# A change to a kernel

A Trainium2 kernel in Tile. Each change is traced through the code before it is run; then its result is given, and at the end why.

## The inputs

From the reference program:

~~~python
kernel_name = 'mk_conv_preact_d4_conv_nchw192_7a8d68'
~~~

The reference program's inputs, by name, type and shape:

~~~text
x: float32 [16, 192, 32, 32]
L0_conv_ln_w: float32 [192]
L0_conv_ln_b: float32 [192]
L0_conv_w_up: float32 [192, 768]
L0_conv_b_up: float32 [768]
L0_conv_conv_k: float32 [384, 4]
L0_conv_conv_b: float32 [384]
L0_conv_w_q: float32 [384, 384]
L0_conv_w_k: float32 [384, 384]
L0_conv_w_i: float32 [1152, 12]
L0_conv_b_i: float32 [12]
L0_conv_w_f: float32 [1152, 12]
L0_conv_b_f: float32 [12]
L0_conv_skip: float32 [384]
L0_conv_mh_w: float32 [384]
L0_conv_mh_b: float32 [384]
L0_conv_w_down: float32 [384, 192]
L0_conv_b_down: float32 [192]
L0_conv_w_lin: float32 [192, 192]
L0_conv_b_lin: float32 [192]
L0_conv_conv2_w: float32 [192, 192, 3, 3]
L0_conv_conv2_b: float32 [192]
L0_conv_bn_g: float32 [192]
L0_conv_bn_b: float32 [192]
L1_conv_preproj_w: float32 [6, 32]
L1_conv_preproj_b: float32 [6]
L1_conv_enc_w: float32 [2, 6, 3]
L1_conv_q_w: float32 [2, 6, 3]
L1_conv_k_w: float32 [2, 6, 3]
L1_conv_q_proj_w: float32 [4, 6]
L1_conv_q_proj_b: float32 [4]
L1_conv_k_proj_w: float32 [4, 6]
L1_conv_k_proj_b: float32 [4]
L1_conv_ln_gamma: float32 [4]
L1_conv_ln_beta: float32 [4]
L1_conv_raw_tau: float32 []
L1_conv_attn_gate: float32 []
L2_conv_w_off: float32 [18, 192, 3, 3]
L2_conv_b_off: float32 [18]
L2_conv_w_def: float32 [192, 1, 3, 3]
L3_conv_w_in: float32 [510, 192, 1, 1]
L3_conv_w_dw: float32 [1020, 1, 3, 3]
L3_conv_fft_w: float32 [510, 1, 1, 2, 2]
L3_conv_w_out: float32 [192, 510, 1, 1]
~~~

## The kernel

This version passes the check below. Parts that the changes do not touch are left out, as marked.

~~~python
import math
from contextlib import ExitStack
from types import SimpleNamespace
import numpy as np
import concourse.bass as bass
import concourse.tile as tile
from concourse import mybir
F32 = mybir.dt.float32
I32 = mybir.dt.int32
BF16 = mybir.dt.bfloat16
AF = mybir.ActivationFunctionType
ALU = mybir.AluOpType
AX = mybir.AxisListType
PSUM = bass.MemoryType.PSUM
ACT = {mybir.EngineType.Activation}
DRAM = bass.MemoryType.DRAM
HW = 1024
HS = 512
def groupstats(nc, pool, mm, cn, x):
    st = pool.tile([96, 2, 2, 6], F32, tag="gnst", name="gnst")
    mv = pool.tile([96, 2, 2], F32, tag="gnmv", name="gnmv")
    for k in range(2):
# ... lines 23 to 29 left out
    gm = pool.tile([96, 2], F32, tag="gngm", name="gngm")
    nc.vector.tensor_copy(gm, pg[:96, 0:2])
    dd = pool.tile([96, 2], F32, tag="gndd", name="gndd")
# ... lines 33 to 36 left out
    pv = mm("pgv")
    nc.tensor.matmul(pv[:96, 0:2], cn.g6, dd, start=True, stop=True)
    yield 1.5
    rs = pool.tile([96, 2], F32, tag="gnrs", name="gnrs")
    nc.scalar.activation(rs, pv[:96, 0:2], AF.Ln, bias=cn.eps5[:96])
    nc.scalar.activation(rs, rs, AF.Exp, scale=-0.5)
    return gm, rs
def groupnorm(nc, pool, mm, cn, x, out):
    gm, rs = yield from groupstats(nc, pool, mm, cn, x)
    nm = pool.tile([96, 2], F32, tag="gnnm", name="gnnm")
    nc.vector.scalar_tensor_tensor(nm, gm, -1.0, rs, ALU.mult, ALU.mult)
    yield 1.5
    for k in range(2):
        xk = x[k] if len(out[k].shape) == 2 else x[k].rearrange("p (r w) -> p r w", w=32)
        nc.scalar.activation(out[k], xk, AF.Identity, bias=nm[:, k:k + 1], scale=rs[:, k:k + 1])
# ... lines 52 to 54 left out
def const_cols(nc, pool, cn, vals):
    t = pool.tile([128, len(vals)], F32, name="constcols")
    for j, (name, v) in enumerate(vals):
        nc.vector.memset(t[:, j:j + 1], v)
        setattr(cn, name, t[:, j:j + 1])
def load(nc, pool, ap, name, eng=None):
    t = pool.tile(list(ap.shape), F32, name=name)
    (eng or nc.sync).dma_start(t, ap)
    return t
def beside(tc, calls):
    first = calls[0]()
    for call in calls[1:]:
        with tc.high_priority():
            ins = call()
        tc.add_manual_dep(ins.ins, first.ins.name,
                          mybir.DependencyInfo(mybir.DependencyClass.NoSync, mybir.DependencyReason.DATA))
def weave(streams):
    streams = [[s[2] if len(s) > 2 else 0.0, s[1], s[0]] for s in streams]
    while streams:
        s = min(streams, key=lambda s: s[0])
        try:
            s[0] += next(s[2]) / s[1]
        except StopIteration:
            streams.remove(s)
def phase_a(tc, d, ydram, stats, cn, nb):
    nc = tc.nc
    with ExitStack() as ctx:
        wp = ctx.enter_context(tc.tile_pool(name="a_w", bufs=1))
        pp = ctx.enter_context(tc.tile_pool(name="a_ps", bufs=3, space=PSUM))
        slots = {"pconv": ("cv", 1), "pdown": ("dz", 1), "pz": ("dz", 1)}
        slots.update({n: ("ch", 2) for n in ("pvt", "pkt", "pinter", "pdc", "pintra", "ph")})
        def mm(name):
            tag, bufs = slots.get(name, ("mm", 2))
            return pp.tile([128, 512], F32, tag=tag, name=name, bufs=bufs)
        se = pp.tile([128, 2, 2, 256], F32, tag="se", name="se", bufs=1)
        dp = ctx.enter_context(tc.tile_pool(name="a_d", bufs=1, space=DRAM))
        gd = dp.tile([2 * nb, 4, 12, 128], F32, name="gd")
        qp = ctx.enter_context(tc.tile_pool(name="a_q", bufs=1))
        sctx = ctx.enter_context(ExitStack())
        sp = sctx.enter_context(tc.tile_pool(name="a_s", bufs=1))
# ... lines 95 to 97 left out
        wq = wp.tile([128, 3, 384], F32, name="wq")
        nc.sync.dma_start(wq, d["w_q"].rearrange("(k p) n -> p k n", p=128))
        wk = wp.tile([128, 3, 384], F32, name="wk")
        nc.sync.dma_start(wk, d["w_k"].rearrange("(k p) n -> p k n", p=128))
        wqk = sp.tile([128, 6, 44], F32, name="wqk")
        nc.sync.dma_start(wqk, d["w_if"][0:768].rearrange("(k p) n -> p k n", p=128))
        wif = wp.tile([128, 3, 44], F32, name="wif")
        nc.sync.dma_start(wif, d["w_if"][768:1152].rearrange("(k p) n -> p k n", p=128))
        bif = load(nc, wp, d["b_if"], "bif")
        wdown = wp.tile([128, 3, 256], F32, name="wdown")
        nc.sync.dma_start(wdown, d["w_down"].rearrange("(k p) n -> p k n", p=128))
        wlin = load(nc, wp, d["w_lin"], "wlin")
        wc2 = wp.tile([128, 5, 4, 192], F32, name="wc2")
        for j, dx in ((0, 0), (3, 2), (1, 1)):
# ... lines 112 to 114 left out
        exp12 = wp.tile([128, 384], F32, name="exp12")
# ... lines 116 to 118 left out
        ones1 = wp.tile([12, 128], F32, name="ones1")
        nc.vector.memset(ones1, 1.0)
        ones2 = wp.tile([128, 2, 128], F32, name="ones2")
        nc.vector.memset(ones2[:, 0, :], 1.0 / 192.0)
        nc.vector.memset(ones2[:, 1, :], 1.0 / 384.0)
        def c192(n):
            return v192[:, :, V192[n]]
        def c128(n, j):
            o = V128[n] + j
            return v128[:, o:o + 1]
        bup = wp.tile([128, 6], F32, name="bup")
# ... lines 130 to 135 left out
        wup2 = wp.tile([128, 2, 768], F32, name="wup2")
# ... lines 137 to 140 left out
        wqT = sp.tile([128, 3, 384], F32, name="wqT")
        nc.sync.dma_start(wqT, d["w_qT"].rearrange("(k p) n -> p k n", p=128))
        wkT = sp.tile([128, 3, 384], F32, name="wkT")
        nc.sync.dma_start(wkT, d["w_kT"].rearrange("(k p) n -> p k n", p=128))
        wg = wp.tile([128, 3, 44], F32, name="wg")
# ... lines 146 to 160 left out
        p1 = ctx.enter_context(tc.tile_pool(name="a_1", bufs=1))
        p2 = ctx.enter_context(tc.tile_pool(name="a_2", bufs=2))
        def t512(name):
            return p2.tile([128, HS], F32, tag="t512", name=name, bufs=4)
        v33_ = []
        for i in range(2):
            t = p1.tile([128, 12, 33], F32, name=f"v33{i}")
            nc.vector.memset(t[:, :, 32:33], 1.0)
            v33_.append(t)
        w12 = p1.tile([76, 512], F32, name="w12")
        nc.vector.memset(w12, 0.0)
        fc = p1.tile([128, 4], F32, name="fc")
        nc.vector.memset(fc, 0.0)
        qbd = p1.tile([128, 3, 2, 128], F32, name="qbd")
        nc.gpsimd.memset(qbd, 0.0)
        yraw_ = [p1.tile([128, 2, 16, 34], F32, name=f"yraw{i}") for i in range(2)]
        for t in yraw_:
            nc.gpsimd.memset(t, 0.0)
        yt = p1.tile([128, 4, 2, 34, 16], F32, name="yt")
        nc.gpsimd.memset(yt, 0.0)
        bn0 = p1.tile([128, nb, 2, 6], F32, name="bn0")
        bn1 = p1.tile([128, nb, 6], F32, name="bn1")
        cst = p1.tile([128, 3, 132], F32, name="cst")
        SC = 32.0 ** -0.5
        tables = "natural_log_exp_and_others"
        nc.scalar.preload_act_table_set(tables)
        def silu(*aps):
            with tc.manual_schedule(engines=ACT):
                nc.scalar.preload_act_table_set("silu_and_others")
                for ap in aps:
                    nc.scalar.activation(ap, ap, AF.Silu)
                nc.scalar.preload_act_table_set(tables)
        xs = [None] * nb
        prev = SimpleNamespace(xin=None, mc=None)
        def norm192(x):
            st = p2.tile([128, 2, 2, 6], F32, tag="gnst", name="gnst")
            mv = p2.tile([128, 2, 2], F32, tag="gnmv", name="gnmv")
# ... lines 198 to 201 left out
            def groups(name, v):
                p = mm(name)
                for k in range(2):
                    for j in range(2):
                        nc.tensor.matmul(p[:, k:k + 1], g192[:, j, k, :], v[:, j:j + 1],
                                         start=(j == 0), stop=(j == 1))
                return p[:, 0:2]
            gm = p2.tile([128, 2], F32, tag="gngm", name="gngm")
            nc.vector.tensor_copy(gm, groups("pgn", mv[:, :, 0]))
            dd = p2.tile([128, 2], F32, tag="gndd", name="gndd")
# ... lines 212 to 214 left out
            rs = p2.tile([128, 2], F32, tag="gnrs", name="gnrs")
# ... lines 216 to 220 left out
        def both(name, w, c0, x):
            p = [mm(name) for _ in range(2)]
            for i in range(2):
                nc.tensor.matmul(p[i], w[:, 0, c0 + i * 128:c0 + (i + 1) * 128], x[:, 0, :], start=True, stop=False)
            beside(tc, [lambda i=i, r=slice(i * 64, i * 64 + 64): nc.tensor.matmul(
                p[i], w[r, 1, c0 + i * 128:c0 + (i + 1) * 128], x[r, 1, :], start=False, stop=True)
                for i in range(2)])
            return p
        def one(name, w, c0, x):
            p = mm(name)
            for k in range(2):
                nc.tensor.matmul(p, w[:, k, c0:c0 + 128], x[:, k, :], start=(k == 0), stop=(k == 1))
            return p
        def front(n, o):
            b, hf = n // 2, n % 2
            if hf == 0:
                x = p1.tile([128, 2, HW], F32, tag="x", name="x")
# ... lines 238 to 248 left out
            hn = p2.tile([128, 2, HS], F32, tag="hn", name="hn")
# ... lines 250 to 260 left out
            xin = p2.tile([128, 3, 3 + HS], F32, tag="xin", name="xin")
# ... lines 262 to 266 left out
            xa = p2.tile([128, 3, HS], F32, tag="xa", name="xa")
# ... lines 268 to 279 left out
            lin = p2.tile([128, 2, HS], F32, tag="lin", name="lin")
# ... lines 281 to 289 left out
            gt = p1.tile([44, HS], F32, tag="gt", name="gt")
# ... lines 291 to 293 left out
            gi = p1.tile([12, HS], F32, tag="gi", name="gi")
            nc.vector.tensor_copy(gi, gt[32:44, :])
            gf = gt[0:12, :]
            lf = p1.tile([12, HS], F32, tag="lf", name="lf")
# ... lines 298 to 301 left out
            m_ = p1.tile([12, 1 + HS], F32, tag="m", name="m")
# ... lines 303 to 307 left out
            mc = p2.tile([12, 1], F32, tag="mc", name="mc")
# ... lines 309 to 320 left out
            wt = p1.tile([12, 4, 128], F32, tag="lf", name="wt")
# ... lines 322 to 325 left out
            mch = p1.tile([12, 4], F32, tag="mch", name="mch")
# ... lines 327 to 331 left out
            qT = p2.tile([128, 3, HS], F32, tag="qT", name="qT")
            kT = p2.tile([128, 3, HS], F32, tag="kT", name="kT")
            for ct in range(3):
# ... lines 335 to 346 left out
                if ct == 1:
# ... lines 348 to 350 left out
                    wtm = p2.tile([128, 4, 76], F32, tag="wtm", name="wtm")
# ... lines 352 to 356 left out
                    fcb = p2.tile([128, 3, 4], F32, tag="fcb", name="fcb")
# ... lines 358 to 363 left out
        def quotients(c, num, ho):
            cs = slice(c * 128, (c + 1) * 128)
            den = p2.tile([128, 12], F32, tag="den", name="den")
# ... lines 367 to 369 left out
            mu = p2.tile([128, 12], F32, tag="mu", name="mu")
            nc.vector.tensor_reduce(mu, num[:, :, 0:32], AX.X, ALU.add)
            nc.vector.tensor_scalar_mul(mu, mu, 1.0 / 32.0)
            hc = p2.tile([128, 12, 32], F32, tag="hc", name="hc")
# ... lines 374 to 378 left out
            vr = p2.tile([128, 12], F32, tag="vr", name="vr")
# ... lines 380 to 417 left out
        def chunks(n, o):
# ... lines 419 to 422 left out
            for c in range(4):
                cs = slice(c * 128, (c + 1) * 128)
                v33 = v33_[c % 2]
                dm = p2.tile([128, 12, 128], F32, tag="dm", name="dm")
# ... lines 427 to 437 left out
                kw = p1.tile([128, 12, 32], F32, tag="kw", name="kw")
# ... lines 439 to 447 left out
                num = p2.tile([128, 12, 33], F32, tag="num", name="num")
# ... lines 449 to 453 left out
                if not (hf == 1 and c == 3):
# ... lines 455 to 460 left out
                    dc = p1.tile([128, 3, 132], F32, tag="dc", name="dc")
# ... lines 462 to 467 left out
                for ct in range(3):
# ... lines 469 to 474 left out
                    pt = p2.tile([128, 512], F32, tag="pt", name="pt")
# ... lines 476 to 487 left out
                if c == 1:
                    sz = p1.tile([128, 3, HS], F32, tag="sz", name="sz")
# ... lines 490 to 496 left out
            late.todo = output(n, o, last, sz)
        def conv(b):
            taps = [(0, 0), (0, 1), (0, 2), (1, 0), (1, 2)]
            assert late.made == b + 1
            for m in range(2):
                rows = 32 if m == 0 else 16
                n = rows * 16
                if m == 0:
                    yo = [t512("yo") for _ in range(2)]
                else:
                    both = t512("yo")
                    yo = [both[:, 0:n], both[:, n:2 * n]]
                for j in (1, 2, 0, 3):
                    pc = mm("pconv")[:, 0:n]
                    for i, (part, dy) in enumerate(taps):
                        if m == 0:
                            nc.tensor.matmul(pc, wc2[:, i, j, 0:128], yt[:, j, part, dy:dy + 32, :],
                                             start=(i == 0), stop=(i == 4))
                        else:
                            beside(tc, [lambda hf=hf: nc.tensor.matmul(
                                pc[hf * 64:hf * 64 + 64], wc2[:, i, j, 128:192],
                                yt[:, j, part, hf * 16 + dy:hf * 16 + dy + 16, :],
                                start=(i == 0), stop=(i == 4)) for hf in range(2)])
                    if j == 1:
                        c1 = t512("c1")[:, 0:n]
                        nc.scalar.activation(c1, pc, AF.Identity, bias=c192("conv2_b")[:, m:m + 1])
                    elif j == 2:
                        nc.vector.tensor_tensor(yo[0], c1, pc, ALU.add)
                        nc.vector.tensor_tensor(yo[1], c1, pc, ALU.subtract)
                    else:
                        o_ = yo[0 if j == 0 else 1]
                        nc.vector.tensor_tensor(o_, o_, pc, ALU.add if j == 0 else ALU.subtract)
                    yield 4.4 if m == 0 else 2.6
                if m == 0:
                    for i in range(2):
                        nc.vector.bn_stats(bn0[:, b, i, :], yo[i])
                        nc.sync.dma_start(ydram[b, 0:128, i, :], yo[i])
                else:
                    nc.vector.bn_stats(bn1[:, b, :], both)
                    for hf in range(2):
                        nc.sync.dma_start(ydram[b, 128:192, :, hf * 256:hf * 256 + 256],
                                          both[hf * 64:hf * 64 + 64].rearrange("p (i n) -> p i n", i=2))
            late.convolved = b + 1
            yield 1.0
        late = SimpleNamespace(todo=[7.2], made=0, convolved=0)
        os_ = [SimpleNamespace() for _ in range(2 * nb)]
        def fronts():
            for n in range(2 * nb):
                yield from front(n, os_[n])
        def recurrences():
            for n in range(2 * nb):
                yield from chunks(n, os_[n])
            yield 3.0
            yield from late.todo
        def convolutions():
            for b in range(nb):
                yield from conv(b)
# ... lines 554 to 558 left out
RV = {"preproj_b": (0, 6), "gamma": (6, 4), "beta": (10, 4), "raw_tau": (14, 1), "gate": (15, 1), "ang": (16, 108)}
def angle_sin(nc, pool, out, v, n, name):
    vi = pool.tile([64, n], I32, name=name + "_i")
    vf = pool.tile([64, n], F32, name=name + "_f")
    nc.vector.tensor_copy(vi, v)
    nc.vector.tensor_copy(vf, vi)
    r = pool.tile([64, n], F32, name=name + "_r")
# ... lines 566 to 573 left out
def circuits(nc, d, cn, p1, p2):
    coef = p2.tile([64, 6, 36], F32, name="q_coef")
    gp, gq, gr, gu, nq, nr = (coef[:, i, :] for i in range(6))
    def gates():
        ang = p1.tile([64, 108], F32, name="ang")
        o, n = RV["ang"]
        nc.sync.dma_start(ang, d["rowvec"][0:1, o:o + n].partition_broadcast(64).rearrange("q o n -> q (o n)"))
        s = p1.tile([64, 108], F32, name="q_s")
        c = p1.tile([64, 108], F32, name="q_c")
        v = p1.tile([64, 108], F32, name="q_v")
        nc.vector.tensor_scalar_mul(v, ang, 0.25 / math.pi)
        angle_sin(nc, p1, s, v, 108, "qs")
        v2 = p1.tile([64, 108], F32, name="q_v2")
# ... lines 587 to 590 left out
        sx, sy, sz = (sv[:, :, a] for a in range(3))
        cx, cy, cz = (cv[:, :, a] for a in range(3))
        def prod(a, b_, name):
            t = p1.tile([64, 36], F32, name=name)
            nc.vector.tensor_mul(t, a, b_)
            return t
# ... lines 597 to 614 left out
    def fresh(tag="q_st"):
        return p2.tile([64, 3, 64], F32, tag=tag, name="qst", bufs=2)
    def gate(st, i, g):
        hi, lo = 1 << i, 32 >> i
        sc_ = slice(g, g + 1)
        def half(x, b_, comp):
            w = x.rearrange("p c (h b l) -> p (c h) b l", h=hi, b=2)
            return w[:, comp * hi:(comp + 2) * hi, b_, :]
        new = fresh()
        tmp = p2.tile([64, 2, 64], F32, tag="q_tmp", name="qtmp", bufs=1)
# ... lines 625 to 638 left out
        new = fresh()
        if j == i + 1:
            def part(x, c_, t_):
                return x.rearrange("p k (h c t l) -> p (k h) c t l", h=1 << i, c=2, t=2)[:, :, c_, t_, :]
            def keep(x):
                return x.rearrange("p k (h c m) -> p (k h) c m", h=1 << i, c=2)[:, :, 0, :]
        else:
            def part(x, c_, t_):
                return x.rearrange("p k (t m c) -> p k t m c", t=2, c=2)[:, :, t_, :, c_]
            def keep(x):
                return x.rearrange("p k (m c) -> p (k m) c", c=2)[:, :, 0]
# ... lines 650 to 653 left out
    def pqc(st, which):
        for dpt in range(2):
            for i in range(6):
                st = gate(st, i, which * 12 + dpt * 6 + i)
                yield 1.0
            for i in range(6):
                st = cnot(st, i, (i + 1) % 6)
                if i % 2:
                    yield 0.5
        return st
    def states():
        st = fresh()
        nc.vector.memset(st, 0.0)
        nc.vector.tensor_copy(st[:, 1, :], cn.ident[0:64, 0:64])
        enc = yield from pqc(st, 0)
        ekeep = p2.tile([64, 3, 64], F32, name="q_enc")
        nc.vector.tensor_copy(ekeep, enc)
        for w in range(2):
            st = yield from pqc(ekeep, 1 + w)
            for r in range(2):
                nc.vector.tensor_copy(cn.lqk[r * 64:r * 64 + 64, w, :], st[:, 1:3, :].rearrange("p c l -> p (c l)"))
            yield 1.0
    gates()
    return states()
def phase_b(tc, d, out, ydram, stats, cn, nb):
    nc = tc.nc
    with ExitStack() as ctx:
        wp = ctx.enter_context(tc.tile_pool(name="b_w", bufs=1))
        p1 = ctx.enter_context(tc.tile_pool(name="b_1", bufs=1))
        p2 = ctx.enter_context(tc.tile_pool(name="b_2", bufs=2))
        dp = ctx.enter_context(tc.tile_pool(name="b_d", bufs=1, space=DRAM))
        pp = ctx.enter_context(tc.tile_pool(name="b_ps", bufs=2, space=PSUM))
        def big(name):
            return pp.tile([128, 1024], F32, tag="big", name=name, bufs=2)
        def mm(name):
            return pp.tile([128, 512], F32, tag="mm", name=name, bufs=2)
        def mmb(name):
            return pp.tile([128, 1024], BF16, tag="mm", name=name, bufs=2)
        def ps(tag):
            return pp.tile([128, 512], F32, tag=tag, name=tag, bufs=1)
        def sb(tag, bufs, n=HW):
            return lambda name: p2.tile([128, n], F32, tag=tag, name=name, bufs=bufs)
        v4, e4, u4 = sb("v4", 5), sb("e4", 3), sb("u4", 3)
        u8 = sb("u8", 2, 2048)
        psit, xp, u384 = sb("psit", 2, HS), sb("xp", 2, HS), sb("u384", 2, 384)
        def pairs(name):
            return p2.tile([128, 2, 192], F32, tag=name, name=name, bufs={"acc": 3, "xt": 2}[name])
        def xtile(name):
            return p2.tile([96, 2, HW], F32, tag="x", name=name, bufs=2)
        v96 = load(nc, wp, d["v96"], "v96b")
        preproj = load(nc, wp, d["preproj"], "preproj")
        rv = wp.tile([128, 16], F32, name="rv")
        nc.sync.dma_start(rv, d["rowvec"][0:1, 0:16].partition_broadcast(128).rearrange("q o n -> q (o n)"))
        def row(n):
            o, m = RV[n]
            return rv[:, o:o + m]
        zsgn = load(nc, wp, d["zsgn"], "zsgn")
        projT = load(nc, wp, d["projT"], "projT")
        woff = wp.tile([96, 2, 9, 32], F32, name="woff")
        nc.sync.dma_start(woff, d["w_off"].rearrange("(k p) t n -> p k t n", p=96))
        wdef = wp.tile([128, 9, 192], F32, name="wdef")
        nc.sync.dma_start(wdef.rearrange("p t c -> p (t c)"),
                          d["w_def"].partition_broadcast(128).rearrange("q o n -> q (o n)"))
        gridb = wp.tile([128, 8, 18], F32, name="gridb")
        nc.sync.dma_start(gridb.rearrange("p t c -> p (t c)"), d["grid"])
        boff = wp.tile([128, 18], F32, name="boff")
        nc.sync.dma_start(boff, d["b_off"].partition_broadcast(128).rearrange("q n o -> q (n o)"))
        nc.vector.tensor_tensor(gridb, gridb, boff.unsqueeze(1).to_broadcast([128, 8, 18]), ALU.add)
        wdw = wp.tile([128, 24, 4], F32, name="wdw")
        nc.sync.dma_start(wdw[:, :, 0:3], d["w_dw"].rearrange("p (n x) -> p n x", x=3))
        nc.vector.tensor_copy(wdw[:, :, 3], wdw[:, :, 2])
        wa, wb, wc, wd = (wdw[:, :, i] for i in range(4))
        nc.vector.tensor_add(wc, wa, wd)
        nc.vector.tensor_add(wb, wb, wc)
        nc.vector.scalar_tensor_tensor(wc, wc, -2.0, wb, ALU.mult, ALU.add)
        wout = wp.tile([128, 2, 2, 192], F32, name="wout")
        nc.sync.dma_start(wout, d["w_out"])
        win = wp.tile([96, 2, 512], F32, name="win")
        nc.sync.dma_start(win, d["w_in"].rearrange("(k p) a n -> p k (a n)", p=96))
        fft = wp.tile([128, 4, 2, 2], F32, name="fft")
# ... lines 734 to 738 left out
        amat = wp.tile([128, 2, 52], F32, name="amat")
# ... lines 740 to 742 left out
        tw = wp.tile([128, 8], F32, name="tauw")
# ... lines 744 to 756 left out
        rtau = wp.tile([128, 2], F32, name="rtau")
# ... lines 758 to 762 left out
        bn = wp.tile([96, 2, 2], F32, name="bnmv")
        bsc = wp.tile([96, 2], F32, name="bnsc")
        bsh = wp.tile([96, 2], F32, name="bnsh")
        for k in range(2):
            nc.vector.bn_aggr(bn[:, k, :], bnst[:, k, :, :, :].rearrange("p b h s -> p (b h s)"))
        nc.scalar.activation(bsc, bn[:, :, 1], AF.Ln, bias=cn.eps5[:96])
        nc.scalar.activation(bsc, bsc, AF.Exp, scale=-0.5)
        nc.vector.tensor_mul(bsc, bsc, v96[:, :, V96["bn_g"]])
        nc.vector.tensor_mul(bsh, bn[:, :, 0], bsc)
        nc.vector.tensor_sub(bsh, v96[:, :, V96["bn_b"]], bsh)
        xpad = p1.tile([96, 2, 34, 34], F32, name="xpad")
        nc.gpsimd.memset(xpad, 0.0)
        pad = p1.tile([128, 2, 4, 34 * 16], F32, name="pad")
        nc.gpsimd.memset(pad, 0.0)
        vo = [p1.tile([128, 8, 96], F32, name=f"vo{i}") for i in range(2)]
        for t in vo:
            nc.vector.memset(t[:, :, 32:64], 1.0)
        qp, kp, kdp = (p1.tile([128, n, 128], BF16, name=name) for name, n in (("qp", 8), ("kp", 8), ("kdp", 4)))
        kt_, qt_ = ([p1.tile([128, HW], BF16, name=f"{name}{i}") for i in range(2)] for name in ("kt", "qt"))
        kd = p1.tile([128, HS], BF16, name="kd")
# ... lines 783 to 786 left out
        identb = wp.tile([128, 128], BF16, name="identb")
        nc.vector.tensor_copy(identb, cn.ident)
        zero = e4("zero")
        nc.vector.memset(zero[:35, 0:768], 0.0)
        xg = []
        for i in range(2):
            t = dp.tile([1156, 768], F32, name=f"xg{i}")
# ... lines 794 to 796 left out
        xnd = dp.tile([nb, 192, HW], F32, name="xnd")
        mxd = dp.tile([nb * 3, 2, 3, 8 * 128], BF16, name="mxd")
        x1d, x2d, x3d = (dp.tile([nb, 192, HW], F32, name=f"x{i}d") for i in range(1, 4))
        def rows(ap):
            return ap.rearrange("p (r w) -> p r w", w=32)
        left = [SimpleNamespace() for _ in range(nb)]
        done = [nb] + [0] * 5
        g = SimpleNamespace(**locals())
        def stream(i, work):
            for b in range(nb):
                assert done[i] > b
                yield from work(g, b, left[b])
                done[i + 1] = b + 1
# ... lines 810 to 812 left out
def vectors(g, b, left):
    nc, cn, p1, p2, d = g.nc, g.cn, g.p1, g.p2, g.d
    big, mm, v4, row = g.big, g.mm, g.v4, g.row
# ... lines 816 to 832 left out
    for tt in range(8):
# ... lines 834 to 841 left out
    mu = p1.tile([128, 48], F32, tag="xqm", name="xqm")
# ... lines 843 to 847 left out
    sd = p1.tile([128, 48], F32, tag="xqd", name="xqd")
# ... lines 849 to 851 left out
    nc.scalar.activation(sd, sd, AF.Exp, scale=0.5)
# ... lines 853 to 874 left out
    zr = p1.tile([128, HS], F32, tag="zr", name="zr")
    k8v = k8.rearrange("p (t h) g a -> p t h g a", h=6)
    def products(pr):
        psi = v4("psi").rearrange("p (t h a b) -> p t h a b", t=8, h=2, a=8)
        for hh in range(2):
            nc.vector.tensor_tensor(psi[:, :, hh],
                                    k8v[:, :, pr * 2 + hh, 0, :].unsqueeze(3).to_broadcast([128, 8, 8, 8]),
                                    k8v[:, :, pr * 2 + hh, 1, :].unsqueeze(2).to_broadcast([128, 8, 8, 8]), ALU.mult)
        return psi.rearrange("p t h a b -> p t (h a b)")
    psi = products(0)
    yield 2.0
    for pr in range(3):
        ps = []
        for hf in range(2):
            pt = mm("ppsi")
            for j in range(4):
                nc.tensor.transpose(pt[:, j * 128:(j + 1) * 128], psi[:, hf * 4 + j, :], cn.ident)
            ps.append(g.psit("psiT"))
            nc.scalar.activation(ps[hf], pt, AF.Identity)
            yield 2.0
        prob = {}
        for w in range(2):
            for hf in range(2):
                pc = big("pcirc")
                beside(g.tc, [lambda hh=hh, r=slice(hh * 64, hh * 64 + 64): nc.tensor.matmul(
                    pc[:, hh * HS:(hh + 1) * HS], cn.lqk[r, w, :], ps[hf][r, :], start=True, stop=True)
                    for hh in range(2)])
                prob[w, hf] = v4("prob")
                nc.scalar.activation(prob[w, hf], pc, AF.Square)
                yield 2.0
        pz = mm("pz")
        for hh in range(2):
# ... lines 907 to 911 left out
        if pr == 0:
            nc.scalar.activation(zr, pz, AF.Identity, bias=g.projb)
        else:
            nc.vector.tensor_tensor(zr, zr, pz, ALU.add)
        if pr < 2:
            psi = products(pr + 1)
        yield 2.0
    pzt = mm("pzt")
    for j in range(4):
        nc.tensor.transpose(pzt[:, j * 128:(j + 1) * 128], zr[:, j * 128:(j + 1) * 128], cn.ident)
    qk = p1.tile([128, 8, 2, 6, 4], F32, tag="qk", name="qk")
    for w in range(2):
        nc.scalar.activation(qk.rearrange("p (f j) w h d -> p f j w (h d)", f=2)[:, :, :, w, :],
                             pzt.rearrange("p (j w f c) -> p w f j c", j=4, w=2, f=2)[:, w, :, :, 0:24], AF.Identity)
    qf = qk.rearrange("p t w h d -> p (t w h) d")
    m4 = p1.tile([128, 96], F32, tag="m4", name="m4")
    nc.vector.tensor_reduce(m4, qf, AX.X, ALU.add)
# ... lines 929 to 932 left out
    nc.vector.tensor_reduce(m4, s4, AX.X, ALU.add)
    nc.scalar.activation(m4, m4, AF.Ln, scale=0.25, bias=cn.eps5)
    nc.scalar.activation(m4, m4, AF.Exp, scale=-0.5)
    nc.vector.tensor_tensor(qf, qf, m4.unsqueeze(2).to_broadcast([128, 96, 4]), ALU.mult)
# ... lines 937 to 940 left out
    kr = p1.tile([128, 8, 6], F32, tag="kr", name="kr")
# ... lines 942 to 949 left out
    left.parts = p2.tile([128, 3, 600], BF16, tag="parts", name="parts")
    thirds(nc.vector, t2[:, 384:984], [left.parts[:, i, :] for i in range(3)])
    yield 4.0
def thirds(eng, x, parts):
    for i, part in enumerate(parts):
        eng.tensor_copy(part, x)
        if i < 2:
            eng.tensor_sub(x, x, part)
def attention(g):
    nc, cn, p2 = g.nc, g.cn, g.p2
    big, e4, row, left = g.big, g.e4, g.row, g.left
    pairs = [(b, pr) for b in range(g.nb) for pr in range(3)]
    def rows_of(src, dst):
        n = src.shape[1]
        pt = g.mmb("paug")[:, 0:n * 128]
        for j in range(n):
            nc.tensor.transpose(pt[:, j * 128:(j + 1) * 128], src[:, j, :], g.identb)
        nc.scalar.activation(dst, pt, AF.Identity)
    def largest(i):
        b, pr = pairs[i]
        assert g.done[1] > b
        parts, vo = left[b].parts, g.vo[i % 2]
# ... lines 972 to 974 left out
        for hh in range(2):
            h, o = pr * 2 + hh, hh * 64
            for j in range(3):
# ... lines 978 to 983 left out
                nc.scalar.copy(g.qp[:, :, o:o + 45].rearrange("p t (i j c) -> p t i j c", i=3, j=3)[:, :, j],
                                      key[:, :, 0:5].unsqueeze(2).to_broadcast([128, 8, 3, 5]))
        yield 2.0
        rows_of(g.kp, kT)
        rows_of(g.kdp, g.kd)
        rows_of(g.qp, qT)
        yield 3.0
        pv = g.mm("pv").rearrange("p (t h e) -> p t h e", t=8, h=2)
        for tt in range(8):
            nc.tensor.transpose(pv[:, tt].rearrange("p h e -> p (h e)"), xn[:, tt * 128:(tt + 1) * 128],
                                cn.ident[:64, :64])
        for hh in range(2):
            nc.scalar.activation(vo[:, :, hh * 64:hh * 64 + 32], pv[:, :, hh, :], AF.Copy, scale=row("gate"))
        yield 2.0
        mx = p2.tile([128, 2, 8], F32, tag="mx", name="mx")
        for tt in range(8):
            pd, pm = None, None
            for src in (g.kd, kT):
                pm = big("pmax")
                beside(g.tc, [lambda hh=hh, r=slice(hh * 64, hh * 64 + 64): nc.tensor.matmul(
                    pm[:, hh * HS:(hh + 1) * HS], qT[r, tt * 128:(tt + 1) * 128], src[r, 0:HS],
                    start=True, stop=True) for hh in range(2)])
                if pd is None:
                    pd, up = pm, e4("up")
                    nc.scalar.activation(up, pd, AF.Relu)
                    yield 1.2
# ... lines 1010 to 1016 left out
        pm = g.mm("pmq")
        nc.tensor.transpose(pm[:16, 0:128], mx.rearrange("p h t -> p (h t)"), cn.ident)
        mr = p2.tile([16, 128], F32, tag="mr", name="mr", bufs=1)
        nc.scalar.activation(mr, pm[:16, 0:128], AF.Identity, scale=-1.0)
        mp = p2.tile([16, 3, 128], BF16, tag="mp", name="mp", bufs=1)
        thirds(nc.vector, mr, [mp[:, j, :] for j in range(3)])
        for hh in range(2):
            nc.sync.dma_start(g.mxd[i, hh].rearrange("j (t n) -> t j n", t=8), mp[hh * 8:hh * 8 + 8])
        for hh in range(2):
            nc.sync.dma_start(qT[hh * 64 + 45:hh * 64 + 48, :], g.mxd[i, hh])
        yield 1.0
    todo = SimpleNamespace(sums=lambda: None, ends=iter(()))
    def values(i):
        b, pr = pairs[i]
        kT, qT, vo = g.kt_[i % 2], g.qt_[i % 2], g.vo[i % 2]
        for hf in range(2):
            s = slice(hf * HS, (hf + 1) * HS)
            po = []
            def weigh(tt, pe, po=po):
                if tt == 0:
                    po.append(g.ps("pav"))
                beside(g.tc, [lambda hh=hh: nc.tensor.matmul(
                    po[0][hh * 64:hh * 64 + 64], vo[:, tt, hh * 32:hh * 32 + 64],
                    pe[:, hh * HS:(hh + 1) * HS], start=(tt == 0), stop=(tt == 7)) for hh in range(2)])
            last = None
            for tt in range(8):
                ps = big("pscore")
                beside(g.tc, [lambda hh=hh, r=slice(hh * 64, hh * 64 + 64): nc.tensor.matmul(
                    ps[:, hh * HS:(hh + 1) * HS], kT[r, tt * 128:(tt + 1) * 128], qT[r, s],
                    start=True, stop=True) for hh in range(2)])
                pe = e4("pexp")
                nc.scalar.activation(pe, ps, AF.Exp)
                yield 1.2
                if tt == 0:
                    todo.sums()
                else:
                    weigh(*last)
                    if tt == 1:
                        yield from todo.ends
                last = tt, pe
                yield 1.2
            pc = p2.tile([128, HS], F32, tag="pavc", name="pavc", bufs=1)
            rd = p2.tile([128, HS], F32, tag="rd", name="rd", bufs=1)
            parts = [(slice(0, 32), slice(32, 64)), (slice(96, 128), slice(64, 96))]
            def sums(last=last, weigh=weigh, po=po, pc=pc, rd=rd):
                weigh(*last)
                nc.scalar.activation(pc, po[0], AF.Identity)
                for num, den in parts:
                    nc.scalar.activation(rd[num, :], pc[den], AF.Ln)
                    nc.scalar.activation(rd[num, :], rd[num, :], AF.Exp, scale=-1.0)
            def ends(hf=hf, s=s, pc=pc, rd=rd):
                if pr + hf == 0:
                    left[b].x = g.xtile("att")
                att = left[b].x
                for hh, (num, den) in enumerate(parts):
                    h = pr * 2 + hh
                    nc.vector.tensor_tensor(att[(h % 3) * 32:(h % 3) * 32 + 32, h // 3, s], pc[num], rd[num, :],
                                            ALU.mult)
                yield 1.0
                if pr + hf == 3:
                    for k in range(2):
                        x1 = g.v4("x1")[:96]
                        nc.sync.dma_start(x1, g.x1d[b, k * 96:k * 96 + 96, :])
                        nc.vector.tensor_add(att[:, k, :], att[:, k, :], x1)
                        nc.sync.dma_start(g.x2d[b, k * 96:k * 96 + 96, :], att[:, k, :])
                        yield 1.5
                    g.done[2] = b + 1
            todo.sums, todo.ends = sums, ends()
# ... lines 1085 to 1095 left out
def offsets(g):
    for b in range(g.nb):
        assert g.done[2] > b and g.done[3] + 2 > b
        spent = 0.0
        for cost in layer2_offsets(g, b, g.left[b]):
            spent += cost
            yield cost
        g.done[5] = b + 1
        while spent < 140.0:
            spent += 1.0
            yield 1.0
def gathers(g):
    late = SimpleNamespace(tail=iter(()))
    for b in range(g.nb):
        assert g.done[5] > b
        yield from layer2_gathers(g, b, g.left[b], late)
    yield from late.tail
def layer2_offsets(g, b, left):
    nc, cn, p1, p2, mm = g.nc, g.cn, g.p1, g.p2, g.mm
# ... lines 1115 to 1121 left out
    def differences(t):
        o = t * 128
        df = p2.tile([96, 2, 418], F32, tag="df3", name="df3")
        dx, dy, dd = df[:, :, 0:162], df[:, :, 162:290], df[:, :, 290:418]
        m, n = min(162, 1155 - o), min(128, 1122 - o)
        if m < 162:
            nc.gpsimd.memset(df[:, :, 0:290], 0.0)
        nc.gpsimd.tensor_sub(dx[:, :, 0:m], flat[:, :, o + 1:o + 1 + m], flat[:, :, o:o + m])
        nc.gpsimd.tensor_sub(dy[:, :, 0:n], flat[:, :, o + 34:o + 34 + n], flat[:, :, o:o + n])
        nc.gpsimd.tensor_sub(dd, dx[:, :, 34:162], dx[:, :, 0:128])
        return dx, dy, dd
# ... lines 1133 to 1136 left out
        dx, dy, dd = ready
# ... lines 1138 to 1148 left out
    po = mm("poffc")
    for t in range(9):
        dy, dx = t // 3, t % 3
# ... lines 1152 to 1164 left out
    pos = p1.tile([128, n], F32, tag="pos", name="pos")
# ... lines 1166 to 1170 left out
    fi = p1.tile([128, n], I32, tag="fi", name="fi")
    nc.vector.tensor_copy(fi, pos)
    fl = p1.tile([128, n], F32, tag="fl", name="fl")
    nc.vector.tensor_copy(fl, fi)
    t1 = p1.tile([128, n], F32, tag="fi", name="t1")
# ... lines 1176 to 1179 left out
    iv = p1.tile([128, n // 2], F32, tag="iv", name="iv")
    nc.vector.scalar_tensor_tensor(iv, flv[:, :, 0], 34.0, flv[:, :, 1], ALU.mult, ALU.add)
    ix = p2.tile([128, n // 2], I32, tag="ix", name="ix")
    nc.vector.tensor_scalar_add(ix, iv, 35.0)
    w2 = p2.tile([128, 2, n // 2], F32, tag="w2", name="w2")
# ... lines 1185 to 1187 left out
def layer2_gathers(g, b, left, late):
    nc, cn, p2, mm = g.nc, g.cn, g.p2, g.mm
    xg, ix, w2 = g.xg[b % 2], left.ix, left.w2
    taps = [(block, t) for block in range(4) for t in range(9)]
    def read(n):
        block, t = taps[n]
        part = []
        for j in range(2):
            c = (block * 2 + j) * 9 + t
            gt = p2.tile([128, 768], F32, tag="gt", name="gt", bufs=6)
            nc.gpsimd.indirect_dma_start(out=gt, out_offset=None, in_=xg,
                                         in_offset=bass.IndirectOffsetOnAxis(ap=ix[:, c:c + 1], axis=0))
            part.append((j, gt, c))
        return part
    def tail(block, po):
        df = g.u384("df")
        nc.scalar.activation(df, po[:, 0:384], AF.Identity)
# ... lines 1205 to 1224 left out
        for j, gt, c in part:
            nc.vector.scalar_tensor_tensor(gt[:, 0:384], gt[:, 384:768], w2[:, 1, c:c + 1], gt[:, 0:384],
                                           ALU.mult, ALU.add)
        for j, gt, c in part:
# ... lines 1229 to 1238 left out
def layer3(g, b, left):
    nc, cn, p2 = g.nc, g.cn, g.p2
    mm, u8, u4 = g.mm, g.u8, g.u4
# ... lines 1242 to 1259 left out
    nm = p2.tile([96, 2], F32, tag="gnnm", name="gnnm")
# ... lines 1261 to 1266 left out
    ge, hev = [], [None, None]
    def rows_in(gt):
        for ab in range(2):
            ph = g.big("phad").rearrange("p (i j n) -> p i j n", i=2, j=2)
            for f in range(4):
                for k in range(2):
                    nc.tensor.matmul(ph[:, f // 2, f % 2, :], g.win[:, k, ab * 256 + gt * 128:ab * 256 + gt * 128 + 128],
                                     hd[:, f // 2, f % 2, k, :], start=(k == 0), stop=(k == 1))
                if f % 2:
                    yield 1.0
            low = [g.u384("low")[:, 0:256] for j in range(2)]
            for j in range(2):
                nc.scalar.activation(low[j], ph[:, 1, j, :], AF.Copy, scale=g.fft[:, 2 + j, ab, gt:gt + 1])
            yield 2.0
            for j in range(2):
                dst = g.pad[:, ab, j, 16:528].rearrange("p (y r w) -> p r y w", r=2, w=16)
                for r, op in enumerate((ALU.add, ALU.subtract)):
                    nc.vector.scalar_tensor_tensor(dst[:, r], ph[:, 0, j, :].rearrange("p (y w) -> p y w", w=16),
                                                   g.fft[:, j, ab, gt:gt + 1], low[j].rearrange("p (y w) -> p y w", w=16),
                                                   ALU.mult, op)
            yield 0.5
    def planes():
        oe = [u4("oe") for ab in range(2)]
        col = lambda ap: ap.rearrange("p (y w) -> p y w", w=16)
        for o, op in enumerate((ALU.subtract, ALU.add)):
            for ab in range(2):
                nc.vector.tensor_tensor(oe[ab][:, o * HS:(o + 1) * HS], g.pad[:, ab, 0, 16:528], g.pad[:, ab, 1, 16:528], op)
        for o in range(2):
            for ab in range(2):
                v = col(oe[ab][:, o * HS:(o + 1) * HS])
                dst = col(g.pad[:, ab, 2 + o, 16:528])
                if o == 0:
                    nc.vector.tensor_sub(dst[:, :, 1:16], v[:, :, 0:15], v[:, :, 1:16])
                    nc.scalar.activation(dst[:, :, 0:1], v[:, :, 0:1], AF.Copy, scale=-1.0)
                else:
                    nc.vector.tensor_sub(dst[:, :, 0:15], v[:, :, 1:16], v[:, :, 0:15])
                    nc.scalar.activation(dst[:, :, 15:16], v[:, :, 15:16], AF.Copy, scale=-1.0)
    for gt in range(2):
        ge.append(u8("gelu").rearrange("p (e s) -> p e s", e=2))
        yield from rows_in(gt)
        planes()
        yield 4.0
        for eo in range(2):
            dv = [u4("dc") for ab in range(2)]
            def step(ab, v, dy, out, add, act=False):
                o = ((ab * 2 + gt) * 2 + eo) * 3 + dy
                src, w = g.pad[:, ab, v, dy * 16:dy * 16 + HS], g.wdw[:, o, (1, 2, 0, 3)[v]:(1, 2, 0, 3)[v] + 1]
                if act:
                    nc.scalar.activation(out, src, AF.Copy, scale=w)
                else:
                    nc.vector.scalar_tensor_tensor(out, src, w, add, ALU.mult, ALU.add)
            half = [[dv[ab][:, c * HS:(c + 1) * HS] for c in range(2)] for ab in range(2)]
            for dy in range(3):
                for v in range(2):
                    for ab in range(2):
                        step(ab, v, dy, half[ab][v], half[ab][v], act=(dy == 0))
                if dy:
                    yield 3.6
            for dy in range(3):
                if dy == 0:
                    for ab in range(2):
                        nc.vector.tensor_sub(half[ab][1], half[ab][0], half[ab][1])
                    for ab in range(2):
                        nc.vector.scalar_tensor_tensor(half[ab][0], half[ab][0], 2.0, half[ab][1],
                                                       ALU.mult, ALU.subtract)
                for c in range(2):
                    for ab in range(2):
                        step(ab, 2 + c, dy, half[ab][c], half[ab][c])
                yield 3.6 if dy else 7.2
            with g.tc.manual_schedule(engines=ACT):
                nc.scalar.activation(ge[gt][:, eo, :], dv[0], AF.Gelu)
                nc.scalar.preload_act_table_set("natural_log_exp_and_others")
            nc.vector.tensor_mul(ge[gt][:, eo, :], ge[gt][:, eo, :], dv[1])
    def total(m, s, po):
        xo = g.xp("xo")[:96]
        nc.sync.dma_start(xo, g.x3d[b, m * 96:m * 96 + 96, s])
        xc = xo.rearrange("p (n c) -> p c n", c=2)
        nc.vector.tensor_add(xc, xc, po[:96].rearrange("p (c n) -> p c n", c=2))
        nc.sync.dma_start(g.out[b, m * 96:m * 96 + 96, s], xo)
    for m in range(2):
# ... lines 1347 to 1355 left out
def network(tc, d, out, nb):
    nc = tc.nc
    with ExitStack() as ctx:
        cp = ctx.enter_context(tc.tile_pool(name="c_1", bufs=1))
        dp = ctx.enter_context(tc.tile_pool(name="c_d", bufs=1, space=DRAM))
        cn = SimpleNamespace()
        cn.ident = load(nc, cp, d["ident"], "ident")
        cn.g6 = load(nc, cp, d["g6"], "g6")
        const_cols(nc, cp, cn, [("eps5", 1e-5), ("one", 1.0), ("lnsc", -0.5 * math.log(32.0)), ("hpi", math.pi / 2)])
        cn.lqk = cp.tile([128, 2, 128], F32, name="lqk")
        ydram = dp.tile([nb, 192, 2, HS], F32, name="ydram")
        stats = dp.tile([192, nb, 2, 6], F32, name="stats")
        phase_a(tc, d, ydram, stats, cn, nb)
        phase_b(tc, d, out, ydram, stats, cn, nb)
def pack(inp):
# ... lines 1371 to 1375 left out
    nb = f["x"].shape[0]
    a = {"x": f["x"].reshape(nb, 192, 1024)}
    last = np.r_[0:192, 128:192]
    def parts(v):
        v = v[last]
        return v.reshape(2, 128, *v.shape[1:]).swapaxes(0, 1)
# ... lines 1382 to 1384 left out
    def c128(v):
        return v.reshape(-1, 128).T
# ... lines 1387 to 1416 left out
    pb[:, :, 0:24] = np.tile(np.stack([L1["q_proj_b"], L1["k_proj_b"]])[:, None], (1, 2, 6))
# ... lines 1418 to 1460 left out
def kernel(**inputs):
    import concourse.bacc as bacc
    from concourse.bass_utils import run_bass_kernel_spmd
    arrays = pack(inputs)
    nb = arrays["x"].shape[0]
    nc = bacc.Bacc("TRN2", target_bir_lowering=False, num_devices=1)
    d = {k: nc.dram_tensor(k + "_in", v.shape, F32, kind="ExternalInput").ap() for k, v in arrays.items()}
    out = nc.dram_tensor("out", [nb, 192, HW], F32, kind="ExternalOutput").ap()
    with tile.TileContext(nc) as tc:
        network(tc, d, out, nb)
    r = run_bass_kernel_spmd(nc, [{k + "_in": v for k, v in arrays.items()}], core_ids=[0])
    return r.results[0]["out"].reshape(nb, 192, 32, 32)
~~~

## The check

Each version is built for the chip and then run in the instruction-level simulator with its race detector on. The run must end, and the outputs must be finite and agree with the reference within bounds. A version can fail by a data race, a semaphore race, a deadlock, NaN or inf, wrong values, a read of memory that it has not written, or a refusal by the build. The simulator fills memory that was never written with NaN and refuses most reads of bytes that still belong to an earlier tile. Tile gives a tile its slot at its first write; tiles of one tag take their slots in the order in which the code first writes them, while other ready work may be reordered; a deadlock over slots is found when the kernel is built. The race detector takes semaphore waits and drains, with what follows from them, as order. Queue order serves between TensorE's matmuls and transposes, except in the row-tile case below; on another engine it does not order a compute instruction's write after an earlier compute instruction's read, whatever the distance. It also counts as data races, when nothing orders them, two engines on one PSUM bank and 32-partition quadrant, reads included; two matmuls from different row tiles of one tiling mode into one bank and quadrant; and two Pool instructions in which different Q7 cores both read or both write the same 16 partitions, the cores being counted from each operand's start partition. A wait on an engine's compute instruction covers its earlier compute instructions. Most reads of SBUF or PSUM bytes last written under another tensor's name are refused, padding included.

## Change 1, to the kernel above

~~~diff
--- before.py
+++ after.py
@@ -707,7 +707,8 @@
         def row(n):
             o, m = RV[n]
             return rv[:, o:o + m]
-        zsgn = load(nc, wp, d["zsgn"], "zsgn")
+        zsgn = e4("zsgn")[:6, 0:128]
+        nc.sync.dma_start(zsgn, d["zsgn"])
         projT = load(nc, wp, d["projT"], "projT")
         woff = wp.tile([96, 2, 9, 32], F32, name="woff")
         nc.sync.dma_start(woff, d["w_off"].rearrange("(k p) t n -> p k t n", p=96))
@@ -722,6 +723,15 @@
         wdw = wp.tile([128, 24, 4], F32, name="wdw")
         nc.sync.dma_start(wdw[:, :, 0:3], d["w_dw"].rearrange("p (n x) -> p n x", x=3))
         nc.vector.tensor_copy(wdw[:, :, 3], wdw[:, :, 2])
+        wraw = wp.tile([128, 24, 3], F32, name="wraw")
+        nc.vector.tensor_copy(wraw, wdw[:, :, 0:3])
+        dtaps = {}
+        for gt, eo in ((0, 0),):
+            t = wp.tile([128, 9, 128], F32, name=f"dtap{gt}{eo}")
+            dtaps[gt, eo] = [t[:, i, :] for i in range(9)]
+            for i in range(9):
+                nc.scalar.activation(t[:, i, :], cn.ident, AF.Copy,
+                                     scale=wraw[:, ((2 + gt) * 2 + eo) * 3 + i // 3, i % 3:i % 3 + 1])
         wa, wb, wc, wd = (wdw[:, :, i] for i in range(4))
         nc.vector.tensor_add(wc, wa, wd)
         nc.vector.tensor_add(wb, wb, wc)
@@ -774,9 +784,9 @@
         nc.gpsimd.memset(xpad, 0.0)
         pad = p1.tile([128, 2, 4, 34 * 16], F32, name="pad")
         nc.gpsimd.memset(pad, 0.0)
-        vo = [p1.tile([128, 8, 96], F32, name=f"vo{i}") for i in range(2)]
+        vo = [p1.tile([128, 544], F32, name=f"vo{i}") for i in range(2)]
         for t in vo:
-            nc.vector.memset(t[:, :, 32:64], 1.0)
+            nc.vector.memset(t[:, 512:544], 1.0)
         qp, kp, kdp = (p1.tile([128, n, 128], BF16, name=name) for name, n in (("qp", 8), ("kp", 8), ("kdp", 4)))
         kt_, qt_ = ([p1.tile([128, HW], BF16, name=f"{name}{i}") for i in range(2)] for name in ("kt", "qt"))
         kd = p1.tile([128, HS], BF16, name="kd")
@@ -919,7 +929,7 @@
     pzt = mm("pzt")
     for j in range(4):
         nc.tensor.transpose(pzt[:, j * 128:(j + 1) * 128], zr[:, j * 128:(j + 1) * 128], cn.ident)
-    qk = p1.tile([128, 8, 2, 6, 4], F32, tag="qk", name="qk")
+    qk = p1.tile([128, HS], F32, tag="zr", name="qk")[:, 0:384].rearrange("p (t w h d) -> p t w h d", t=8, w=2, h=6)
     for w in range(2):
         nc.scalar.activation(qk.rearrange("p (f j) w h d -> p f j w (h d)", f=2)[:, :, :, w, :],
                              pzt.rearrange("p (j w f c) -> p w f j c", j=4, w=2, f=2)[:, w, :, :, 0:24], AF.Identity)
@@ -992,8 +1002,8 @@
         for tt in range(8):
             nc.tensor.transpose(pv[:, tt].rearrange("p h e -> p (h e)"), xn[:, tt * 128:(tt + 1) * 128],
                                 cn.ident[:64, :64])
-        for hh in range(2):
-            nc.scalar.activation(vo[:, :, hh * 64:hh * 64 + 32], pv[:, :, hh, :], AF.Copy, scale=row("gate"))
+        nc.scalar.activation(vo[:, 0:512].rearrange("p (t e) -> p t e", t=8), pv.rearrange("p t h e -> p t (h e)"),
+                             AF.Copy, scale=row("gate"))
         yield 2.0
         mx = p2.tile([128, 2, 8], F32, tag="mx", name="mx")
         for tt in range(8):
@@ -1025,6 +1035,9 @@
         for hh in range(2):
             nc.sync.dma_start(qT[hh * 64 + 45:hh * 64 + 48, :], g.mxd[i, hh])
         yield 1.0
+    def summing(vo, o):
+        v = vo[:, o:o + 32]
+        return bass.AP(v.tensor, v.offset, [v.ap[0], [512 - o, 2], v.ap[1]])
     todo = SimpleNamespace(sums=lambda: None, ends=iter(()))
     def values(i):
         b, pr = pairs[i]
@@ -1036,7 +1049,7 @@
                 if tt == 0:
                     po.append(g.ps("pav"))
                 beside(g.tc, [lambda hh=hh: nc.tensor.matmul(
-                    po[0][hh * 64:hh * 64 + 64], vo[:, tt, hh * 32:hh * 32 + 64],
+                    po[0][hh * 64:hh * 64 + 64], summing(vo, tt * 64 + hh * 32),
                     pe[:, hh * HS:(hh + 1) * HS], start=(tt == 0), stop=(tt == 7)) for hh in range(2)])
             last = None
             for tt in range(8):
@@ -1057,7 +1070,7 @@
                 yield 1.2
             pc = p2.tile([128, HS], F32, tag="pavc", name="pavc", bufs=1)
             rd = p2.tile([128, HS], F32, tag="rd", name="rd", bufs=1)
-            parts = [(slice(0, 32), slice(32, 64)), (slice(96, 128), slice(64, 96))]
+            parts = [(slice(0, 32), slice(32, 64)), (slice(64, 96), slice(96, 128))]
             def sums(last=last, weigh=weigh, po=po, pc=pc, rd=rd):
                 weigh(*last)
                 nc.scalar.activation(pc, po[0], AF.Identity)
@@ -1285,8 +1298,30 @@
                                                    g.fft[:, j, ab, gt:gt + 1], low[j].rearrange("p (y w) -> p y w", w=16),
                                                    ALU.mult, op)
             yield 0.5
+    last = b >= g.nb - 2
+    if b == g.nb - 2:
+        new = [(gt, eo) for gt, eo in ((0, 0), (0, 1), (1, 0), (1, 1)) if (gt, eo) not in g.dtaps]
+        room = [t[:, i * 128:i * 128 + 128] for t in [g.v4("dtap") for _ in range((len(new) * 9 + 7) // 8)]
+                for i in range(8)]
+        for i, (gt, eo) in enumerate(new):
+            g.dtaps[gt, eo] = room[i * 9:i * 9 + 9]
+            for j, t in enumerate(g.dtaps[gt, eo]):
+                nc.scalar.activation(t, cn.ident, AF.Copy,
+                                     scale=g.wraw[:, ((2 + gt) * 2 + eo) * 3 + j // 3, j % 3:j % 3 + 1])
+    def conv(oe, gt, eo, c, out):
+        po = mm("pdc")
+        col = lambda ap: ap.rearrange("p (y w) -> p y w", w=16)
+        pix, odd, even = col(po), col(oe[:, 0:HS]), col(oe[:, HS:2 * HS])
+        src = ((odd, -1), (even, 0), (odd, 0)) if c == 0 else ((even, 0), (odd, 0), (even, 1))
+        order = sorted(((dy, dx) for dy in range(3) for dx in range(3)), key=lambda t: t != (1, 1))
+        for n, (dy, dx) in enumerate(order):
+            v, sx = src[dx]
+            y0, y1, x0, x1 = max(0, 1 - dy), min(32, 33 - dy), max(0, -sx), min(16, 16 - sx)
+            nc.tensor.matmul(pix[:, y0:y1, x0:x1], g.dtaps[gt, eo][dy * 3 + dx],
+                             v[:, y0 + dy - 1:y1 + dy - 1, x0 + sx:x1 + sx], start=(n == 0), stop=(n == 8))
+        nc.scalar.activation(out, po, AF.Identity)
     def planes():
-        oe = [u4("oe") for ab in range(2)]
+        oe = [g.e4("oe") if last else u4("oe") for ab in range(2)]
         col = lambda ap: ap.rearrange("p (y w) -> p y w", w=16)
         for o, op in enumerate((ALU.subtract, ALU.add)):
             for ab in range(2):
@@ -1301,10 +1336,11 @@
                 else:
                     nc.vector.tensor_sub(dst[:, :, 0:15], v[:, :, 1:16], v[:, :, 0:15])
                     nc.scalar.activation(dst[:, :, 15:16], v[:, :, 15:16], AF.Copy, scale=-1.0)
+        return oe
     for gt in range(2):
         ge.append(u8("gelu").rearrange("p (e s) -> p e s", e=2))
         yield from rows_in(gt)
-        planes()
+        oe = planes()
         yield 4.0
         for eo in range(2):
             dv = [u4("dc") for ab in range(2)]
@@ -1316,21 +1352,25 @@
                 else:
                     nc.vector.scalar_tensor_tensor(out, src, w, add, ALU.mult, ALU.add)
             half = [[dv[ab][:, c * HS:(c + 1) * HS] for c in range(2)] for ab in range(2)]
+            onpe = (gt, eo) in (((0, 0), (0, 1), (1, 0), (1, 1)) if last else ((0, 0),))
+            abs_ = range(1) if onpe else range(2)
             for dy in range(3):
+                if onpe and dy:
+                    conv(oe[1], gt, eo, dy - 1, half[1][dy - 1])
                 for v in range(2):
-                    for ab in range(2):
+                    for ab in abs_:
                         step(ab, v, dy, half[ab][v], half[ab][v], act=(dy == 0))
                 if dy:
                     yield 3.6
             for dy in range(3):
                 if dy == 0:
-                    for ab in range(2):
+                    for ab in abs_:
                         nc.vector.tensor_sub(half[ab][1], half[ab][0], half[ab][1])
-                    for ab in range(2):
+                    for ab in abs_:
                         nc.vector.scalar_tensor_tensor(half[ab][0], half[ab][0], 2.0, half[ab][1],
                                                        ALU.mult, ALU.subtract)
                 for c in range(2):
-                    for ab in range(2):
+                    for ab in abs_:
                         step(ab, 2 + c, dy, half[ab][c], half[ab][c])
                 yield 3.6 if dy else 7.2
             with g.tc.manual_schedule(engines=ACT):
~~~

### Trace

1. Hunks in order.
- `zsgn` moves from pool `b_w` to tag `e4` (3 slots of 4096 bytes), view `[:6, 0:128]`, filled by DMA.
- `wraw` [128,24,3] and `dtap00` [128,9,128] are new. ACT builds diagonal tap matrices from `cn.ident`.
- `vo` shrinks from 8x96 to 544 columns, with its ones at 512:544.
- `qk` moves to tag `zr` (1 slot).
- One ACT copy fills `vo[:, 0:512]`.
- `summing` builds a two-run AP for the stationary operand of `weigh`.
- `parts` swaps numerator and denominator for head 1.
- `layer3` gains `last`, four `v4("dtap")` tiles at `b == g.nb - 2`, and `conv` on PSUM tag `mm`. `oe` is returned and kept.
- `step` runs only for ab=0 when `onpe`.

2. `zsgn`. `e4` is bound before the new line, so the name exists. The DMA writes 6x128, and its consumer is in lines left out. The next `e4` tile is `zero`, then attention's tiles. Three slots leave two free even while `zsgn` lives. Whether 6x128 is the array's shape and where its last reader stands are unseen, so nothing is charged here.

3. `wraw`. Is it copied before the in-place changes? `nc.vector.tensor_copy(wraw, wdw[:, :, 0:3])` precedes `nc.vector.tensor_add(wc, wa, wd)`, which overwrites column 2. Tile orders the later write after the read, so `wraw` holds raw w0, w1, w2. The row index `((2 + gt) * 2 + eo) * 3 + dy` equals `((ab * 2 + gt) * 2 + eo) * 3 + dy` at ab=1. Its maximum is (3*2+1)*3+2 = 23, within 24. The scale is a [128,1] fp32 operand, legal on ScalarE.

4. Space. Added: 9*128*4 = 4608 for `dtap00` and 24*3*4 = 288 for `wraw`, 4896 bytes. Saved: `vo` 2*(3072-2176) = 1792, `qk` 1536, `zsgn` 512 by data, 3840 bytes. Growth is about 1 KiB per partition before padding. The full sum cannot be formed from printed lines.

5. `vo` contents. The transposes write `pv[:, tt]`, 64 columns each for tt=0..7, so all 512 columns exist before the ACT copy. Column tt*64+hh*32+e holds head hh. The memset covers 512:544, and no later write reaches it. Every stationary byte is written under the same tile.

6. `summing`. At tt=0, hh=0: o=0, runs 0:32 and 512:544. At tt=3, hh=1: o=224, step 288, second run at 512. At tt=7, hh=1: o=480, step 32, runs 480:512 and 512:544, ending exactly at the tile's end. The partition entry `v.ap[0]` remains dim 0, and the later steps stay inside one row, as the Trainium skill's SBUF page requires. M is 64, the output partitions are hh*64..+64, and the two outputs lie in disjoint quadrants of the `pav` bank. The AP keeps `v.tensor`, so its accesses still name `vo`.

7. `parts`. Head 1 now gives V in output partitions 64:96 and sums in 96:128. `(slice(64, 96), slice(96, 128))` agrees. `rd[num]` is written by ACT before the multiply, and `pc[num]` and `rd[num]` both start in quadrant 2. Correct.

8. `qk` in the `zr` slot. Could `qk` wait on itself? `qk` is written from `pzt`, whose transposes are the last printed readers of `zr`. They can finish without `qk`, so the slot frees. The next batch's `zr` waits for the readers of `qk`, which precede it. The 384 columns are 8*2*6*4 and contiguous, so both rearranges hold.

9. The convolution algebra. `oe` part 0 is pad0-pad1, odd; part 1 is pad0+pad1, even. The vector path gives half0 = wb*S+wc*D, with S=(e+o)/2, D=(e-o)/2, wb=w0+w1+w2 and wc=w1-w0-w2. That is w1*e+(w0+w2)*o. Adding w0*(o[x-1]-o[x]) leaves w0*o[x-1]+w1*e+w2*o[x]. `src` for c=0 is (odd,-1),(even,0),(odd,0), the same. For c=1, w0*e+w1*o+w2*e[x+1] matches (even,0),(odd,0),(even,1).

10. Edges and flags. `sorted` puts (1,1) first, since False sorts first. There dy=1 gives y 0:32 and sx=0 gives x 0:16, so the `start` matmul writes all 512 columns. Next, (0,0) at c=0 writes y 1:32, x 1:16 from rows 0:31, columns 0:15. The last, (2,2) at c=1, writes y 0:31, x 0:15 from rows 1:32, columns 1:16. The missing border terms are the zero padding. Accumulation stays in one bank with one `start`, which the Trainium skill's PSUM page allows.

11. `u4` slots for an early batch, three slots. `oe0`, `oe1`, `dc0`, `dc1` are asked for in order. Four tiles, three slots: is that a cycle? Only `oe[1]` reaches `conv`. `oe0` ends in `planes`, so `dc1` can take its slot while `oe1` and `dc0` live. `conv` at dy=1 and dy=2 fills `half[1][0]` and `half[1][1]`, all of `dc1`, before the multiply. `oe1` then frees for the eo=1 tiles. No cycle.

12. `e4` in the last two batches. For gt=0 `oe1` stays to eo=1; gt=1 takes the free slot and `oe0`'s. If attention of batch nb-1 were still interleaved, `up` could wait for `oe`, and `pdc` could stand behind `pmq` in tag `mm`. `layer3(nb-2)` follows gathers of nb-2, which follow offsets, which `offsets` pads to 140 cost units while attention proceeds. The weave weights are left out, so overlap is not shown.

13. `v4` room. `new` has 3 pairs, 27 matrices, (27+7)//8 = 4 tiles, 32 places. Those four are held into the last batch, leaving one slot. `vectors` needs four `prob` at once, but runs far ahead of `layer3`. Attention's `x1` needs one at a time to progress. All 27 matrices are written before use. `g` holds `dtaps` and `wraw`, both locals before `SimpleNamespace(**locals())`. Hidden `v4` users cannot be judged.

14. `pdc`. Nine matmuls and one ACT read run with no yield between, so one `mm` slot is held briefly. Its output slot depends on earlier vector and ACT work only. Tile orders the PE writes before the ACT read of the bank.

15. Weighing. No printed line gives a wrong value, an unwritten read or an illegal operand. The riskiest new access is `oe[1]` kept alive into `conv` with tight slots; `oe0`'s release in `planes` closes it for early batches. The remaining risk is a slot deadlock in `e4` or `v4` near the end, or space. The forecast is a pass.

Verdict before the run: it passes the check (chance of passing: 73 in 100).

### Result

The version was refused by the build.

~~~text
AssertionError: matmul: the stationary operand (lhsT) lowers to [[544, 128], [512, 2], [1, 32]], which must be a [K, M] pattern with exactly one free dimension (got 3 dims including the partition dim); slice or rearrange lhsT so its free dims merge (the compiler back end: "RHS AP can only have one free dimension")
  line 1066, in values: weigh(*last)
  line 1051, in weigh: beside(g.tc, [lambda hh=hh: nc.tensor.matmul(
  line 65, in beside: first = calls[0]()
  line 1051, in <lambda>: beside(g.tc, [lambda hh=hh: nc.tensor.matmul(
~~~

## Trying a fix

The build refuses `weigh`'s stationary operand: after the partition entry [544, 128] it has the free entries [512, 2] and [1, 32], where one is required. For `tt` = 0, `hh` = 0, `summing` starts at column 0 and steps 512 - 0 to the ones, then 32 columns by 1. The gap is not 32, so the two entries do not merge; only at `tt` = 7, `hh` = 1, with offset 480, would they. The line `return bass.AP(...)` set this off; step 6 checked bounds and partitions but not the count of free dimensions. A repair needs plain 32-column operands. Splitting each head into a value matmul and a ones matmul keeps the 544-column `vo`; the old 8x96 layout would add 1792 bytes.

~~~diff
--- before.py
+++ after.py
@@ -1036,7 +1036,4 @@
             nc.sync.dma_start(qT[hh * 64 + 45:hh * 64 + 48, :], g.mxd[i, hh])
         yield 1.0
-    def summing(vo, o):
-        v = vo[:, o:o + 32]
-        return bass.AP(v.tensor, v.offset, [v.ap[0], [512 - o, 2], v.ap[1]])
     todo = SimpleNamespace(sums=lambda: None, ends=iter(()))
     def values(i):
@@ -1049,7 +1046,8 @@
                 if tt == 0:
                     po.append(g.ps("pav"))
-                beside(g.tc, [lambda hh=hh: nc.tensor.matmul(
-                    po[0][hh * 64:hh * 64 + 64], summing(vo, tt * 64 + hh * 32),
-                    pe[:, hh * HS:(hh + 1) * HS], start=(tt == 0), stop=(tt == 7)) for hh in range(2)])
+                beside(g.tc, [lambda hh=hh, q=q, o=o: nc.tensor.matmul(
+                    po[0][hh * 64 + q:hh * 64 + q + 32], vo[:, o:o + 32],
+                    pe[:, hh * HS:(hh + 1) * HS], start=(tt == 0), stop=(tt == 7))
+                    for hh in range(2) for q, o in ((0, tt * 64 + hh * 32), (32, 512))])
             last = None
             for tt in range(8):
~~~

Each stationary operand becomes one unit-step run of 32 columns. The four outputs start at partitions 0, 32, 64 and 96, one quadrant each, so every `start` clears only its own quadrant's `has_written` bits, and `parts` still matches. All use the full 128 rows, so no row tiles collide. The new risk is the 32-column tile at 96. The build stopped before the convolution and the end of the trace, so slot deadlocks in `v4` or `e4`, or lack of space, may still appear. A pass is somewhat likelier than not. Chance of passing: 60 in 100.

The patched version passed the check.

The run confirms that the operand fault is cured and that the tile at partition 96 is accepted; the patched version was not run on a chip. The convolution and slot use passed along with it. "A repair needs plain 32-column operands" is too strong: one 64-column run, as in the first kernel's `vo[:, tt, hh * 32:hh * 32 + 64]`, has one free dimension too. The patch adds two matmuls per `weigh`: four instead of two.

## Why change 1 failed

The deciding rule comes from the build: after the partition, the stationary operand of a plain matmul (no `perf_mode=DoubleRow`) has one free dimension, so `summing`'s two runs are legal only where they meet as one. Before the change, `vo` had a block of ones between the two heads' values in each of its eight blocks. That made `vo[:, tt, hh * 32:hh * 32 + 64]` one contiguous run for either head.

On a chip. The build refuses this version, so no program exists and nothing reaches a chip.

The trace in hindsight. Step 6 is right about bounds, partitions and quadrants, but it took for granted that an engine's general operand form, with several dimensions, also serves the stationary side. The printed code hinted otherwise: the replaced layout repeated the ones in each of its eight blocks, and the other printed stationary operands are single runs. The Trainium skill's TensorE page describes the weights by a per-partition column count, so the hint was worth a lower forecast, though it was not proof.

Step 15 is false where it found no illegal operand and named `oe[1]` as the riskiest new access. Its worry about slots and space did not come true in the patched version, which keeps the 544-column `vo`.

To carry over. When a change gives a matmul a new stationary operand, write out its pattern for every trip and confirm that the dimensions after the partition merge into one. Bounds and partition checks do not cover this.
